# A change to a kernel

A Trainium2 kernel in Tile for eight cores. Each change is traced through the code before it is run; then its result is given, and at the end why.

## The inputs

From the reference program:

~~~python
kernel_name = 'mk_prb_d1_jaxref_r4_b4c94a'
~~~

The reference program's inputs, by name, type and shape, before any split over the cores:

~~~text
L0_attn_x: bfloat16 [4, 2048, 256]
L0_attn_Wq: bfloat16 [256, 256]
L0_attn_bq: bfloat16 [256]
L0_attn_Wk: bfloat16 [256, 256]
L0_attn_bk: bfloat16 [256]
L0_attn_Wv: bfloat16 [256, 256]
L0_attn_bv: bfloat16 [256]
L0_attn_Wp: bfloat16 [256, 256]
L0_attn_bp: bfloat16 [256]
L0_attn_bias_table: bfloat16 [499, 16]
L0_attn_temperature: bfloat16 [1]
L0_ffn_w1: bfloat16 [1024, 256]
L0_ffn_b1: bfloat16 [1024]
L0_ffn_w2: bfloat16 [256, 1024]
L0_ffn_b2: bfloat16 [256]
~~~

## The kernel

This version passes the check below.

~~~python
import numpy as np
import ml_dtypes
import concourse.bass as bass
import concourse.tile as tile
from concourse import mybir
from contextlib import ExitStack
FP = mybir.dt.float32
BF = mybir.dt.bfloat16
ALU = mybir.AluOpType
ACTF = mybir.ActivationFunctionType
AX = mybir.AxisListType
ET = mybir.EngineType
NTOK = 2048
EMB = 256
NH = 16
NHG = 4
NT = 16
WLEN = 768
SLOTS = 3
HEAD_KT = 4
QK_BOUND = 40.0
BUSY = 0
GUARD_ENGINES = [ET.PE, ET.Activation, ET.DVE]
BIAS_BOUND = 20.0
QB = [(0, 512), (512, 256), (768, 128), (896, 128)]
KORD = [0, 1, 2, 3, 4, 5, 8, 9, 10, 11, 12, 13, 6, 7, 14, 15]
BIAS = {(6, 0): 1, (7, 0): 0, (7, 1): 1, (14, 0): 3, (15, 0): 2, (15, 1): 3}
def input_shard_spec():
    return {"L0_attn_x": (("core_a", "core_b"), None, None)}
def kernel(tc, ins, outs):
    nc = tc.nc
    out = outs[0]
    pid = nc.partition_id()
    half = pid % 2
    ident_np = np.eye(128, dtype=np.float32).astype(ml_dtypes.bfloat16)
    ident_d = nc.inline_tensor(ident_np, name="ident_c")
    flip_d = nc.inline_tensor(np.ascontiguousarray(ident_np[::-1]), name="flip_c")
    scr = nc.dram_tensor("bias_scr", [NH, WLEN], BF)
    scr2 = nc.dram_tensor("bias_scr2", [NH, 512], BF)
    with ExitStack() as st:
        con = st.enter_context(tc.sbuf_pool(name="con", bufs=1))
        wk = st.enter_context(tc.sbuf_pool(name="wk", bufs=2))
        pp = st.enter_context(tc.sbuf_pool(name="pp", bufs=5))
        w1p = st.enter_context(tc.sbuf_pool(name="w1p", bufs=1))
        dr = st.enter_context(tc.tile_pool(name="dr", bufs=1, space=bass.MemoryType.DRAM))
        ps_s = st.enter_context(tc.psum_pool(name="ps_s", bufs=2))
        ps_a = st.enter_context(tc.psum_pool(name="ps_a", bufs=1))
        ps_m = st.enter_context(tc.psum_pool(name="ps_m", bufs=1))
        st.enter_context(tc.manual_schedule(engines={ET.Activation, ET.PE, ET.DVE, ET.Pool}))
        nc.scalar.preload_act_table_set("natural_log_exp_and_others")
        xo = con.tile([128, NT, EMB], BF, name="xo")
        xv = ins["L0_attn_x"][0].rearrange("(i two p) c -> two p i c", two=2, p=128)
        own = xv[bass.ds(half, 1)].rearrange("o p i c -> (o p) i c")
        oth = xv[bass.ds(1 - half, 1)].rearrange("o p i c -> (o p) i c")
        nc.sync.dma_start(out=xo[:, 0:2], in_=own[:, 0:2])
        nc.sync.dma_start(out=xo[:, 2:4], in_=own[:, 2:4])
        wraw = {}
        def load_w(nm, eng):
            t = con.tile([128, 2, EMB], BF, name="raw" + nm)
            eng.dma_start(out=t[:], in_=ins["L0_attn_" + nm].rearrange("(k p) c -> p k c", p=128))
            wraw[nm] = t
        load_w("Wk", nc.scalar)
        load_w("Wq", nc.scalar)
        ident = con.tile([128, 128], BF, name="ident")
        nc.scalar.dma_start(out=ident[:], in_=ident_d[:, :])
        brow = con.tile([1, 3, NH, 32], BF, name="brow")
        nc.gpsimd.memset(brow[:], 0.0)
        nc.gpsimd.memset(brow[:, 1, :, 16:17], 1.0)
        tmp1 = con.tile([128, 1], BF, name="tmp1")
        with nc.allow_non_contiguous_dma(reason="padded bias rows"):
            nc.scalar.dma_start(out=tmp1[:], in_=ins["L0_attn_temperature"][:].partition_broadcast(128))
            for k, nm in enumerate(("bq", "bk", "bv")):
                nc.sync.dma_start(out=brow[:, k, :, 0:16], in_=ins["L0_attn_" + nm].rearrange("(o h d) -> o h d", o=1, d=16))
            nc.sync.dma_start(out=xo[:, 4:8], in_=own[:, 4:8])
            load_w("Wv", nc.sync)
        nc.sync.dma_start(out=xo[:, 8:12], in_=oth[:, 0:4])
        tab = con.tile([128, 4, NH], BF, name="tab")
        tv = ins["L0_attn_bias_table"]
        nc.sync.dma_start(out=xo[:, 12:16], in_=oth[:, 4:8])
        flip = con.tile([128, 128], BF, name="flip")
        wpad = {}
        for nm in ("Wk", "Wq"):
            t = con.tile([128, 2, NH, 32], BF, name="pad" + nm)
            nc.gpsimd.memset(t[:], 0.0)
            wpad[nm] = t
        epsb = con.tile([128, 1], FP, name="epsb")
        nc.vector.memset(epsb[:], 1e-5)
        one1 = con.tile([1, 1], BF, name="one1")
        nc.vector.memset(one1[:], 1.0)
        ones = con.tile([128, 128], BF, name="ones")
        nc.vector.memset(ones[:], 1.0 / 1024.0)
        wz = con.tile([128, 512], BF, name="wz")
        nc.vector.memset(wz[:], 0.0)
        vt = con.tile([128, NT, NH, 32], BF, name="vt")
        nc.gpsimd.memset(vt[:, 0:4, :, 16:32], 1.0)
        nc.gpsimd.memset(vt[:, 4:16, :, 16:32], 1.0)
        wp_pad = con.tile([128, NHG, EMB], BF, name="wp_pad")
        w1n = con.tile([128, 8, EMB], BF, name="w1n")
        w2n = con.tile([128, 2, 1024], BF, name="w2n")
        bpb = con.tile([128, EMB], BF, name="bpb")
        b2b = con.tile([128, EMB], BF, name="b2b")
        b1b = con.tile([128, 8], BF, name="b1b")
        sc = con.tile([128, 1], FP, name="sc")
        bqk = con.tile([128, 3, NHG], FP, name="bqk")
        bqs = con.tile([128, NHG], FP, name="bqs")
        bv_b = con.tile([128, NHG], BF, name="bv_b")
        whl = con.tile([NH, WLEN], BF, name="whl")
        nc.gpsimd.memset(wp_pad[:], 0.0)
        nc.gpsimd.memset(tab[:], 0.0)
        nc.gpsimd.memset(whl[:], 0.0)
        def later_loads():
            nc.sync.dma_start(out=tab[:, 0:3, :], in_=tv[0:384, :].rearrange("(k p) h -> p k h", p=128))
            nc.sync.dma_start(out=tab[0:115, 3, :], in_=tv[384:499, :])
            nc.sync.dma_start(out=flip[:], in_=flip_d[:, :])
            nc.sync.dma_start(out=blk[:], in_=blk_d[:, :])
            nc.sync.dma_start(out=w1n[:], in_=ins["L0_ffn_w1"].rearrange("(t p) c -> p t c", p=128))
            nc.sync.dma_start(out=w2n[:], in_=ins["L0_ffn_w2"].rearrange("(t p) c -> p t c", p=128))
            wpv = ins["L0_attn_Wp"].rearrange("(g j d) c -> j d g c", j=4, d=16)
            for j in range(4):
                nc.sync.dma_start(out=wp_pad[32 * j:32 * j + 16, :, :], in_=wpv[j])
            nc.sync.dma_start(out=bpb[:], in_=ins["L0_attn_bp"][:].partition_broadcast(128))
            nc.sync.dma_start(out=b2b[:], in_=ins["L0_ffn_b2"][:].partition_broadcast(128))
            with nc.allow_non_contiguous_dma(reason="tiny"):
                nc.sync.dma_start(out=b1b[:], in_=ins["L0_ffn_b1"].rearrange("(t p) -> p t", p=128))
        mv = con.tile([128, NT, 2], FP, name="mv")
        rstd = con.tile([128, NT], FP, name="rstd")
        xnT = con.tile([128, 2, NTOK], BF, name="xnT")
        kT = con.tile([128, NHG, NTOK], BF, name="kT")
        qT = con.tile([128, NHG, 1024], BF, name="qT")
        xns = {}
        def stats(i0, n):
            bs = [wk.tile([128, 6], FP, name="bs%d" % k) for k in range(n)]
            for k in range(n):
                nc.vector.bn_stats(bs[k][:], xo[:, i0 + k, :])
                if k:
                    nc.vector.bn_aggr(mv[:, i0 + k - 1, :], bs[k - 1][:])
            nc.vector.bn_aggr(mv[:, i0 + n - 1, :], bs[n - 1][:])
        def ln_rstd(i0, n):
            s = slice(i0, i0 + n)
            nc.scalar.activation(rstd[:, s], mv[:, s, 1], ACTF.Ln, bias=epsb[:])
            nc.scalar.activation(rstd[:, s], rstd[:, s], ACTF.Exp, scale=-0.5)
        def ln_apply(c, zs, eng):
            if c not in xns:
                xns[c] = wk.tile([128, 4, EMB], BF, name="xn")
            for z in zs:
                i = 4 * c + z
                eng.tensor_scalar(xns[c][:, z, :], xo[:, i, :], mv[:, i, 0:1], rstd[:, i:i + 1], op0=ALU.subtract, op1=ALU.mult)
        def transp(c, h):
            pt = ps_m.tile([128, 2, 256], BF, name="M")
            for z in range(2):
                for k in range(2):
                    nc.tensor.transpose(pt[:, k, 128 * z:128 * z + 128], xns[c][:, 2 * h + z, 128 * k:128 * k + 128], ident[:])
            a = 512 * c + 256 * h
            nc.vector.tensor_copy(xnT[:, :, a:a + 256], pt[:])
        def proj_mm(p, nm, g, cs):
            for k in range(2):
                nc.tensor.matmul(p, wpad[nm][:, k, 4 * g:4 * g + 4, :].rearrange("p h d -> p (h d)"), xnT[:, k, cs], start=(k == 0), stop=(k == 1))
        def proj_k(g, a, w):
            p = ps_m.tile([128, w], FP, name="M")
            proj_mm(p[:], "Wk", g, slice(a, a + w))
            nc.vector.tensor_scalar_add(kT[:, g, a:a + w], p[:], bqk[:, 1, g:g + 1])
        def proj_q(g, a, w):
            p = ps_m.tile([128, w], FP, name="M")
            proj_mm(p[:], "Wq", g, slice(a, a + w))
            nc.vector.tensor_scalar(qT[:, g, a:a + w], p[:], bqk[:, 0, g:g + 1], sc[:], op0=ALU.add, op1=ALU.mult)
        def proj_v(i, n=1):
            p = ps_m.tile([128, n, EMB], FP, name="M")
            for z in range(n):
                for k in range(2):
                    nc.tensor.matmul(p[:, z, :], xnT[:, k, 128 * (i + z):128 * (i + z) + 128], wraw["Wv"][:, k, :], start=(k == 0), stop=(k == 1))
            nc.vector.tensor_copy(vt[:, i:i + n, :, 0:16], p[:].rearrange("p z (h d) -> p z h d", d=16))
        biasT = con.tile([128, 4, NH, 128], BF, name="biasT")
        t498 = con.tile([NH, 1], FP, name="t498")
        def bias_prep():
            pb = ps_m.tile([NH, 512], BF, name="M")
            for k in range(4):
                nc.tensor.transpose(pb[:, 128 * k:128 * k + 128], tab[:, k, :], ident[:])
            nc.vector.tensor_copy(t498[:], pb[:, 498:499])
            nc.vector.tensor_scalar(whl[:, 0:499], pb[:, 0:499], t498[:], sc[0:NH, :], op0=ALU.subtract, op1=ALU.mult)
            nc.sync.dma_start(out=scr[:, :], in_=whl[:])
            nc.sync.dma_start(out=scr2[:, :], in_=whl[:, bass.ds(half * 256, 512)])
            sa, sb = scr[:, :], scr2[:, :]
            for blk in range(4):
                if blk < 2:
                    src = bass.AP(sa.tensor, 128 * (1 + 2 * blk), [[1, 128], [WLEN, NH], [1, 128]])
                else:
                    src = bass.AP(sb.tensor, 256 * (blk - 2), [[1, 128], [512, NH], [1, 128]])
                nc.sync.dma_start(out=biasT[:, blk], in_=src)
        alpha1 = con.tile([128, 8], FP, name="alpha1")
        b1 = con.tile([128, 8], FP, name="b1")
        w1T = con.tile([128, 2, 1024], BF, name="w1T")
        w2T = con.tile([128, 8, EMB], BF, name="w2T")
        al2 = con.tile([128, EMB], FP, name="al2")
        hT = con.tile([128, 8, 1024], BF, name="hT")
        base = con.tile([128, 8, EMB], FP, name="base")
        cb = con.tile([128, EMB], FP, name="cb")
        sg = w1p.tile([128, 8, EMB], BF, name="sg")
        sl = w1p.tile([128, 8, EMB], BF, name="sl")
        w2r = w1p.tile([128, 8, EMB], BF, name="w2r")
        bvr = con.tile([128, NHG, 128], BF, name="bvr")
        def f_alpha(z):
            nc.vector.tensor_reduce(alpha1[:, z:z + 1], w1n[:, z, :], axis=AX.X, op=ALU.add, apply_absolute_value=True)
            if z == 7:
                nc.vector.tensor_scalar_mul(alpha1[:], alpha1[:], 1.0 / EMB)
                nc.vector.tensor_copy(b1[:], b1b[:])
        def f_sign(dst, src, z):
            s = slice(2 * z, 2 * z + 2)
            nc.vector.tensor_scalar(sg[:, s, :], src[:, s, :], 0.0, None, op0=ALU.is_gt)
            nc.vector.tensor_scalar(sl[:, s, :], src[:, s, :], 0.0, None, op0=ALU.is_lt)
            nc.vector.tensor_sub(dst[:, s, :], sg[:, s, :], sl[:, s, :])
        def f_w1t(q):
            pt = ps_m.tile([128, 2, 256], BF, name="M")
            for k in range(2):
                for t in range(2):
                    nc.tensor.transpose(pt[:, k, 128 * t:128 * t + 128], sg[:, 2 * q + t, 128 * k:128 * k + 128], ident[:])
            nc.vector.tensor_copy(w1T[:, :, 256 * q:256 * q + 256], pt[:])
        def f_w2t(q):
            pt = ps_m.tile([128, 2, EMB], BF, name="M")
            for t in range(2):
                for d in range(2):
                    nc.tensor.transpose(pt[:, t, 128 * d:128 * d + 128], w2n[:, d, 128 * (2 * q + t):128 * (2 * q + t) + 128], ident[:])
            nc.vector.tensor_copy(w2r[:, 2 * q:2 * q + 2, :], pt[:])
        def f_abs(z):
            s = slice(2 * z, 2 * z + 2)
            nc.vector.tensor_mul(sg[:, s, :], w2T[:, s, :], w2r[:, s, :])
        part = {}
        down_done = set()
        def piece(key, n, z, shape, mm, done):
            if z == 0:
                part[key] = ps_m.tile(shape, FP, name="M")
            mm(part[key], z)
            if z == n - 1:
                done(part.pop(key))
        def f_al2(z):
            def mm(p, z):
                for t in (2 * z, 2 * z + 1):
                    nc.tensor.matmul(p[:], ones[:], sg[:, t, :], start=(t == 0), stop=(t == 7))
            piece("al2", 4, z, [128, EMB], mm, lambda p: nc.vector.tensor_copy(al2[:], p[:]))
        def f_cb(z):
            def mm(p, z):
                for g in (2 * z, 2 * z + 1):
                    nc.tensor.matmul(p[:], bvr[:, g, :], wp_pad[:, g, :], start=(g == 0), stop=(g == NHG - 1))
            def done(p):
                nc.vector.tensor_add(cb[:], p[:], bpb[:])
                nc.vector.tensor_add(cb[:], cb[:], b2b[:])
                for i in range(8):
                    nc.gpsimd.tensor_tensor(base[:, i, :], xo[:, i, :], cb[:], op=ALU.add)
            piece("cb", 2, z, [128, EMB], mm, done)
        def f_up(t, small=False):
            if small:
                ps = [pool.tile([128, 1, 512], FP, name=nm) for pool, nm in ((ps_m, "M"), (ps_a, "acc"))]
            else:
                p = ps_s.tile([128, 2, 512], FP, name="S")
                ps = [p[:, 0:1, :], p[:, 1:2, :]]
            for c in range(2):
                for k in range(2):
                    nc.tensor.matmul(ps[c][:, 0, :], w1T[:, k, 128 * t:128 * t + 128], xnT[:, k, 512 * c:512 * c + 512], start=(k == 0), stop=(k == 1))
            hv = hT[:, t, :].rearrange("p (c f) -> p c f", c=2)
            for o, p in [(hv, p[:])] if not small else [(hv[:, c:c + 1, :], ps[c][:]) for c in range(2)]:
                nc.scalar.activation(o, p, ACTF.Gelu, bias=b1[:, t:t + 1], scale=alpha1[:, t:t + 1])
        def f_down(i, z):
            def mm(p, z):
                for t in range(3 * z, min(8, 3 * z + 3)):
                    nc.tensor.matmul(p[:], hT[:, t, 128 * i:128 * i + 128], w2T[:, t, :], start=(t == 0), stop=(t == 7))
            def done(p):
                down_done.add(i)
                yb = wk.tile([128, EMB], FP, name="yb")
                nc.vector.tensor_mul(yb[:], p[:], al2[:])
                nc.gpsimd.tensor_tensor(base[:, i, :], base[:, i, :], yb[:], op=ALU.add)
            piece("down", 3, z, [128, EMB], mm, done)
        attT = con.tile([128, NHG, 1024], BF, name="attT")
        ob = con.tile([128, 8, EMB], BF, name="ob")
        mask = [16 + (i % 16) for i in range(32)]
        accA = con.tile([128, NHG, 512], FP, name="accA")
        groups = [(0, g, 0, HEAD_KT) for g in range(NHG)]
        groups += [(bi, g, HEAD_KT if bi == 0 else 0, NT) for bi in range(len(QB)) for g in range(NHG)]
        units = []
        for bi, g, n0, n1 in groups:
            m = 512 // QB[bi][1]
            for kg in range(n0 // m, n1 // m):
                for j in range(4):
                    units.append((bi, g, n0, n1, kg, j))
        nb0 = NHG * NT * 4
        tiles = [units[i:min(i + SLOTS, nb0)] for i in range(0, nb0, SLOTS)]
        gelu_at = len(tiles)
        tiles += [units[i:i + SLOTS] for i in range(nb0, len(units), SLOTS)]
        state = {}
        fill = []
        ofill = []
        vfill = []
        blk_np = np.zeros((128, 4, 8), dtype=np.float32)
        for j in range(4):
            blk_np[32 * j:32 * j + 16, j] = 1.0
        blk_d = nc.inline_tensor(blk_np.reshape(128, 32).astype(ml_dtypes.bfloat16), name="blk_c")
        blk = con.tile([128, 32], BF, name="blk")
        nrm = con.tile([128, 2, NHG], BF, name="nrm")
        flag = con.tile([1, 1], mybir.dt.int32, name="flag")
        sqs = {}
        def g_sq(k, g):
            src = (kT, qT)[k][:, g, :]
            w = src.shape[-1]
            sqs[k, g] = wk.tile([128, 2048], BF, name="sq")
            nc.gpsimd.tensor_tensor(sqs[k, g][:, 0:w], src, src, op=ALU.mult)
        def g_norm(k, g):
            sq, w = sqs.pop((k, g)), (512, 256)[k]
            p = ps_m.tile([128, 512], FP, name="M")
            for c in range(4):
                nc.tensor.matmul(p[32 * c:32 * c + 32, 0:w], blk[:], sq[:, w * c:w * c + w], start=True, stop=True, tile_position=(0, 32 * c))
            nc.vector.tensor_reduce(nrm[:, k, g:g + 1], p[:, 0:w], axis=AX.X, op=ALU.max)
        def g_flag():
            p = ps_m.tile([NHG, 2, 128], BF, name="M")
            for k in range(2):
                nc.tensor.transpose(p[:, k, :], nrm[:, k, :], ident[:])
            mx = wk.tile([NHG, 2, 4], FP, name="mx")
            nc.vector.tensor_reduce(mx[:], p[:].rearrange("p k (c j r) -> p k j c r", c=4, r=8), axis=AX.XY, op=ALU.max)
            ok = wk.tile([NH, 8], BF, name="ok")
            nc.vector.memset(ok[:], 1.0)
            nc.vector.tensor_mul(mx[:, 0, :], mx[:, 0, :], mx[:, 1, :])
            nc.vector.tensor_scalar(ok[0:NHG, 0:4], mx[:, 0, :], QK_BOUND * QK_BOUND, None, op0=ALU.is_le)
            bm = wk.tile([NH, 1], FP, name="bm")
            nc.vector.tensor_reduce(bm[:], whl[:, 0:499], axis=AX.X, op=ALU.max, apply_absolute_value=True)
            nc.vector.tensor_scalar(ok[:, 4:5], bm[:], BIAS_BOUND, None, op0=ALU.is_le)
            pf = ps_m.tile([1, 1], FP, name="M")
            for j in range(4):
                nc.tensor.matmul(pf[:], ok[0:NHG, j:j + 1], ok[0:NHG, 5:6], start=(j == 0), stop=False)
            nc.tensor.matmul(pf[:], ok[:, 4:5], ok[:, 5:6], start=False, stop=True)
            nc.vector.tensor_copy(flag[:], pf[:])
        def true_max(scratch):
            for g in range(NHG):
                for i in range(8):
                    nm = wk.tile([128, 128], BF, name="nm")
                    nc.vector.memset(nm[:], 0.0)
                    for j in range(4):
                        r = slice(32 * j, 32 * j + 32)
                        mx2 = wk.tile([128, 2], FP, name="mx2")
                        for c in range(2):
                            S = scratch[c]
                            for d in range(2):
                                a = 1024 * c + 512 * d
                                nc.tensor.matmul(S[:, d, :], qT[r, g, 128 * i:128 * i + 128], kT[r, g, a:a + 512], start=True, stop=True, tile_position=(32 * j, 0))
                            for (kt, il), b in BIAS.items():
                                if il == i and kt // 8 == c:
                                    a = 128 * (kt % 4)
                                    nc.tensor.matmul(S[:, (kt // 4) % 2, a:a + 128], biasT[:, b, 4 * g + j, :], flip[:], start=False, stop=True, skip_group_check=True)
                            nc.vector.tensor_reduce(mx2[:, c:c + 1], S[:, 0:2, :].rearrange("p d k -> p (d k)"), axis=AX.X, op=ALU.max)
                        a = 32 * j + 16
                        nc.vector.tensor_tensor(mx2[:, 0:1], mx2[:, 0:1], mx2[:, 1:2], op=ALU.max)
                        nc.vector.tensor_scalar_mul(nm[:, a:a + 1], mx2[:, 0:1], -1.0)
                    pt = ps_m.tile([128, 128], BF, name="M")
                    nc.tensor.transpose(pt[:], nm[:], ident[:])
                    qs = qT[:, g, 128 * i:128 * i + 128]
                    nc.vector.tensor_add(qs, pt[:], qs)
        def redo_block0(scratch):
            true_max(scratch)
            redo.append(1)
            for t, tu in enumerate(tiles[:gelu_at]):
                P = emit_exp(tu, emit_S(tu, scratch[t % 2]))
                for key in sorted(set(u[:4] for u in tu), key=groups.index):
                    emit_AV(key, tu, P)
                    while vfill:
                        vfill.pop(0)()
            redo.pop()
            for k in range(2):
                emit_S(tiles[gelu_at + k], scratch[k])
        redo = []
        def norm_piece(bi, g, accs, den, a, w):
            q0, qw = QB[bi]
            nc.vector.reciprocal(den[:, a:a + w], den[:, a:a + w])
            nc.vector.tensor_mul(attT[:, g, q0 + a:q0 + a + w], accs[:, a:a + w], den[:, a:a + w])
            if g == NHG - 1 and a + w == qw and not redo:
                for i in range(q0 // 128, (q0 + qw) // 128):
                    for z in range(2):
                        ofill.append(lambda i=i, z=z: out_tile(i, z))
                ofill.append(lambda: send_block(bi))
        def out_tile(i, z):
            assert i in down_done
            def mm(p, z):
                for g in (2 * z, 2 * z + 1):
                    nc.tensor.matmul(p[:], attT[:, g, 128 * i:128 * i + 128], wp_pad[:, g, :], start=(g == 0), stop=(g == NHG - 1))
            piece("out", 2, z, [128, EMB], mm, lambda p: nc.vector.tensor_add(ob[:, i, :], p[:], base[:, i, :]))
        def send_block(bi):
            q0, qw = QB[bi]
            i0, n = q0 // 128, qw // 128
            last = bi == len(QB) - 1
            if last:
                every = con.tile([128, 8, EMB], BF, name="every%d" % bi)
                src, pat = ob[:, i0, :], "R p c -> S p R c"
            else:
                every = dr.tile([8, n, 128, EMB], BF, name="every%d" % bi)
                src, pat = ob[:, i0:i0 + n, :], "R p i c -> S R i p c"
            with tc.collective(replica_groups=[list(range(8))], shared_outs=[every[:]], sems=1) as cc:
                (recv,) = cc.sems
                inc = cc.remote_dma_broadcast_einops(every[:], src, remote_sem=recv, repeat=pat)
                cc.wait_inc(recv, inc, acquire=[every[:]])
            if last:
                ov = out.rearrange("b (i two p) c -> two i p b c", two=2, p=128)
                ev = every[:].rearrange("p (b two) c -> two p b c", two=2)
                for t, eng in enumerate((nc.sync, nc.scalar)):
                    eng.dma_start(out=ov[t, i0], in_=ev[t])
                return
            ov = out.rearrange("b (i two q r) c -> two i q b (r c)", two=2, q=16, r=8)
            ev = every[:].rearrange("(b two) i (q r) c -> two i q b (r c)", two=2, q=16)
            for t in range(2):
                for i in range(n):
                    nc.sync.dma_start(out=ov[t, i0 + i], in_=ev[t, i])
        def finish_head_group(key):
            bi, g, n0, n1 = key
            q0, qw = QB[bi]
            acc = state.pop(key)
            if n1 < NT:
                nc.vector.tensor_copy(accA[:, g, :], acc[:])
                return
            accs = wk.tile([128, 512], FP, name="accs")
            den = wk.tile([128, 512], FP, name="den")
            if n0 == 0:
                nc.vector.tensor_copy(accs[:, 0:qw], acc[:, 0:qw])
            else:
                nc.vector.tensor_add(accs[:], acc[:], accA[:, g, :])
            nc.vector.stream_shuffle(den[:, 0:qw], accs[:, 0:qw], mask)
            if bi == len(QB) - 1 and g == NHG - 1:
                for q in (vfill, ofill):
                    while q:
                        q.pop(0)()
                nc.scalar.activation(den[:, 0:qw], den[:, 0:qw], ACTF.Ln)
                nc.scalar.activation(den[:, 0:qw], den[:, 0:qw], ACTF.Exp, scale=-1.0)
                nc.vector.tensor_mul(attT[:, g, q0:q0 + qw], accs[:, 0:qw], den[:, 0:qw])
                for z in range(2):
                    out_tile(q0 // 128, z)
                send_block(bi)
                return
            for a in range(0, qw, 64):
                vfill.append(lambda a=a: norm_piece(bi, g, accs, den, a, 64))
        def emit_S(tu, S=None, busy=0):
            if S is None:
                S = ps_s.tile([128, SLOTS, 512], FP, name="S")
            if busy:
                nc.tensor.matmul(S[:, 0, 0:busy], ones[:], wz[:, 0:busy], start=True, stop=True)
            for z in range(4):
                for s, (bi, g, _, _, kg, j) in enumerate(tu):
                    q0, qw = QB[bi]
                    m = 512 // qw
                    if z >= m:
                        continue
                    r = slice(32 * j, 32 * j + 32)
                    kt = KORD[kg * m + z]
                    nc.tensor.matmul(S[:, s, z * qw:(z + 1) * qw], kT[r, g, 128 * kt:128 * kt + 128], qT[r, g, q0:q0 + qw], start=True, stop=True, tile_position=(32 * j, 0))
            for s, (bi, g, _, _, kg, j) in enumerate(tu):
                q0, qw = QB[bi]
                m = 512 // qw
                for z in range(m):
                    kt = KORD[kg * m + z]
                    for il in range(2):
                        if (kt, il) in BIAS and q0 <= 128 * il < q0 + qw:
                            a = z * qw + 128 * il - q0
                            nc.tensor.matmul(S[:, s, a:a + 128], flip[:], biasT[:, BIAS[(kt, il)], 4 * g + j, :], start=False, stop=True, skip_group_check=True)
            return S
        def emit_exp(tu, S):
            P = pp.tile([128, SLOTS, 512], BF, name="P")
            n = len(tu)
            nc.scalar.activation(P[:, 0:n, :], S[:, 0:n, :], ACTF.Exp)
            return P
        def emit_AV(key, tu, P):
            bi, g, n0, n1 = key
            q0, qw = QB[bi]
            m = 512 // qw
            if key not in state:
                state[key] = ps_a.tile([128, 512], FP, name="acc")
            acc = state[key]
            for z in range(m):
                for s, u in enumerate(tu):
                    if u[:4] != key:
                        continue
                    n, j = u[4] * m + z, u[5]
                    nc.tensor.matmul(acc[32 * j:32 * j + 32, 0:qw], vt[:, KORD[n], 4 * g + j, :], P[:, s, z * qw:(z + 1) * qw], start=(n == n0), stop=(n == n1 - 1), tile_position=(0, 32 * j))
            if any(u[:4] == key and u[4] == n1 // m - 1 and u[5] == 3 for u in tu):
                finish_head_group(key)
                return True
            return False
        def warm_up(n, w=512):
            for _ in range(n):
                nc.tensor.matmul(warm[:, 0:w], ones[:], wz[:, 0:w], start=True, stop=True)
        warm = ps_a.tile([128, 512], FP, name="acc")
        warm_up(15)
        for nm in ("Wk", "Wq"):
            nc.scalar.copy(wpad[nm][:, :, :, 0:16], wraw[nm][:].rearrange("p k (h d) -> p k h d", d=16))
        stats(0, 4)
        ln_rstd(0, 4)
        nc.vector.tensor_scalar(sc[:], tmp1[:], 0.1, 10.0, op0=ALU.max, op1=ALU.min)
        nc.vector.reciprocal(sc[:], sc[:])
        nc.vector.tensor_scalar_mul(sc[:], sc[:], 1.0 / 16.0)
        pbias = ps_m.tile([128, 3, NHG], FP, name="M")
        for k in range(3):
            for g in range(NHG):
                nc.tensor.matmul(pbias[:, k, g:g + 1], brow[:, k, 4 * g:4 * g + 4, :].rearrange("o h d -> o (h d)"), one1[:], start=True, stop=True)
        ln_apply(0, range(4), nc.vector)
        nc.vector.tensor_copy(bqk[:], pbias[:])
        nc.vector.tensor_copy(bv_b[:], pbias[:, 2, :])
        nc.vector.tensor_scalar_mul(bqs[:], bqk[:, 0, :], sc[:])
        pts = [ps_s.tile([128, 512], BF, name="S") for _ in range(2)]
        for z in range(4):
            for k in range(2):
                nc.tensor.transpose(pts[k][:, 128 * z:128 * z + 128], xns[0][:, z, 128 * k:128 * k + 128], ident[:])
        warm_up(2)
        nc.scalar.copy(xnT[:, 1, 0:512], pts[1][:])
        nc.vector.tensor_copy(xnT[:, 0, 0:512], pts[0][:])
        pq = [ps_s.tile([128, 256], FP, name="S") for _ in range(2)]
        pk = ps_m.tile([128, 512], FP, name="M")
        for k in range(2):
            for z in range(2):
                nc.tensor.matmul(pq[z][:], wpad["Wq"][:, k, 0:4, :].rearrange("p h d -> p (h d)"), xnT[:, k, 256 * z:256 * z + 256], start=(k == 0), stop=(k == 1))
        proj_mm(pk[:], "Wk", 0, slice(0, 512))
        warm_up(3)
        stats(4, 2)
        nc.scalar.activation(qT[:, 0, 0:256], pq[0][:], ACTF.Identity, bias=bqs[:, 0:1], scale=sc[:])
        nc.vector.tensor_scalar(qT[:, 0, 256:512], pq[1][:], bqk[:, 0, 0:1], sc[:], op0=ALU.add, op1=ALU.mult)
        nc.vector.tensor_scalar_add(kT[:, 0, 0:128], pk[:, 0:128], bqk[:, 1, 0:1])
        nc.scalar.activation(kT[:, 0, 128:512], pk[:, 128:512], ACTF.Identity, bias=bqk[:, 1, 0:1])
        stats(6, 2)
        later_loads()
        def V(i):
            return lambda: proj_v(i)
        def K(g, a):
            return lambda: proj_k(g, a, 256)
        def Q(g, a):
            return lambda: proj_q(g, a, 256)
        def T(c, h):
            return lambda: transp(c, h)
        def B(i, n):
            return lambda: stats(i, n)
        slot = {
            0: [lambda: proj_v(0, 2), lambda: ln_rstd(4, 4), lambda: ln_apply(1, range(4), nc.gpsimd), B(8, 1)],
            1: [lambda: proj_v(2, 2), B(9, 1)], 2: [Q(1, 0), B(10, 1)], 3: [Q(1, 256), B(11, 1)],
            4: [K(1, 0), B(12, 1)], 5: [T(1, 0), B(13, 1)], 6: [T(1, 1), B(14, 1)], 7: [K(1, 256), B(15, 1)],
            8: [lambda: proj_q(2, 0, 512)], 9: [K(2, 0), lambda: ln_rstd(8, 8)],
            10: [lambda: ln_apply(2, range(4), nc.gpsimd), lambda: ln_apply(3, range(4), nc.gpsimd), K(0, 512)],
            11: [K(0, 768)], 12: [K(2, 256)], 13: [lambda: proj_q(3, 0, 512)], 14: [K(3, 0)], 15: [V(4)],
            16: [V(5), bias_prep], 17: [K(3, 256)], 18: [T(2, 0)], 19: [T(2, 1)], 20: [K(0, 1024)], 21: [K(0, 1280)],
            22: [V(8)], 23: [V(9)], 24: [T(3, 0)], 25: [T(3, 1)], 26: [V(10)], 27: [K(0, 1536)], 28: [V(11)],
            29: [K(0, 1792)], 30: [V(12)], 31: [V(13)], 32: [V(6)], 33: [V(7)], 34: [V(14)], 35: [V(15)],
        }
        def kl(g):
            return [K(g, 256 * c) for c in range(2, 8)]
        def with_sq(fn, k, g):
            def run():
                fn()
                g_sq(k, g)
            return run
        def N(k, g):
            return lambda: g_norm(k, g)
        def klast(g):
            a = kl(g)
            return a[:-1] + [with_sq(a[-1], 0, g)]
        kl1 = klast(1)
        fill += [with_sq(kl1[0], 0, 0)] + kl1[1:] + [lambda q=q: f_w1t(q) for q in range(4)] + [N(0, 0)] + klast(2) + [N(0, 1)]
        fill += [lambda q=q: f_w2t(q) for q in range(4)] + klast(3) + [N(0, 2)]
        fill += [with_sq(lambda g=g, a=a: proj_q(g, a, 256), 1, g) if a > 512 else Q(g, a) for g in range(4) for a in (512, 768)]
        fill += [N(0, 3)] + [N(1, g) for g in range(4)] + [g_flag]
        late = [lambda z=z: f_al2(z) for z in range(4)] + [lambda z=z: f_cb(z) for z in range(2)]
        vfill += [lambda z=z: f_sign(sg, w1n, z) for z in range(4)]
        vlate = [lambda: nc.vector.tensor_copy(bvr[:], bv_b[:].unsqueeze(2).to_broadcast([128, NHG, 128]))] + [lambda z=z: f_alpha(z) for z in range(8)]
        vlate2 = [lambda z=z: f_sign(w2T, w2r, z) for z in range(4)] + [lambda z=z: f_abs(z) for z in range(4)]
        fill2 = late + [lambda i=i, z=z: f_down(i, z) for i in range(8) for z in range(3)]
        pend = []
        ready = []
        for t, tu in enumerate(tiles):
            if t == gelu_at:
                while fill:
                    fill.pop(0)()
                emit_AV(*pend.pop(0)[1:])
                f_up(0)
                while pend:
                    emit_AV(*pend.pop(0)[1:])
                for u in range(1, 7):
                    f_up(u)
                f_up(7, small=True)
                while vfill:
                    vfill.pop(0)()
                ready = [emit_S(tiles[gelu_at + k]) for k in range(2)]
                nc.scalar.preload_act_table_set("natural_log_exp_and_others")
                safe = nc.values_load(flag[:], engines=GUARD_ENGINES, min_val=0, max_val=2 * NH)
                with tc.If(safe < 4 * NHG + NH, preferred_fallthrough_block=False):
                    redo_block0(ready)
                fill += fill2
            S = ready.pop(0) if ready else emit_S(tu, busy=BUSY if (t < 36 or fill or ofill) else 0)
            P = emit_exp(tu, S)
            if t == 40:
                vfill += vlate
            if t == 54:
                vfill += vlate2
            closing = any(p[0] <= t - 2 and p[1] != pend[0][1] for p in pend) if pend else False
            if t >= 28 and vfill and not closing:
                vfill.pop(0)()
            done = False
            while pend and pend[0][0] <= t - 2 and not (done and pend[0][1] not in state):
                done = emit_AV(*pend.pop(0)[1:]) or done
            for fn in slot.get(t, []):
                fn()
            if t >= 36 and t not in (gelu_at, gelu_at + 1):
                first = [fill, ofill] if (len(fill) > 12 or "down" in part) else [ofill, fill]
                for q in first:
                    if q:
                        q.pop(0)()
                        break
            for key in sorted(set(u[:4] for u in tu), key=groups.index):
                pend.append((t, key, tu, P))
        while pend:
            emit_AV(*pend.pop(0)[1:])
            while vfill:
                vfill.pop(0)()
            while ofill:
                ofill.pop(0)()
~~~

## The check

Each version is built for the chip and then run in the instruction-level simulator with its race detector on. The run must end, and the outputs must be finite and agree with the reference within bounds. A version can fail by a data race, a semaphore race, a deadlock, NaN or inf, wrong values, a read of memory that it has not written, or a refusal by the build. The simulator fills memory that was never written with NaN and refuses most reads of bytes that still belong to an earlier tile. Tile gives a tile its slot at its first write; tiles of one tag take their slots in the order in which the code first writes them, while other ready work may be reordered; a deadlock over slots is found when the kernel is built.

## Change 1, to the kernel above

~~~diff
--- before.py
+++ after.py
@@ -19,7 +19,6 @@
 SLOTS = 3
 HEAD_KT = 4
 QK_BOUND = 40.0
-BUSY = 0
 GUARD_ENGINES = [ET.PE, ET.Activation, ET.DVE]
 BIAS_BOUND = 20.0
 QB = [(0, 512), (512, 256), (768, 128), (896, 128)]
@@ -41,6 +40,7 @@
         con = st.enter_context(tc.sbuf_pool(name="con", bufs=1))
         wk = st.enter_context(tc.sbuf_pool(name="wk", bufs=2))
         pp = st.enter_context(tc.sbuf_pool(name="pp", bufs=5))
+        sqp = st.enter_context(tc.sbuf_pool(name="sqp", bufs=3))
         w1p = st.enter_context(tc.sbuf_pool(name="w1p", bufs=1))
         dr = st.enter_context(tc.tile_pool(name="dr", bufs=1, space=bass.MemoryType.DRAM))
         ps_s = st.enter_context(tc.psum_pool(name="ps_s", bufs=2))
@@ -89,7 +89,7 @@
         nc.vector.memset(one1[:], 1.0)
         ones = con.tile([128, 128], BF, name="ones")
         nc.vector.memset(ones[:], 1.0 / 1024.0)
-        wz = con.tile([128, 512], BF, name="wz")
+        wz = pp.tile([128, 512], BF, name="P")
         nc.vector.memset(wz[:], 0.0)
         vt = con.tile([128, NT, NH, 32], BF, name="vt")
         nc.gpsimd.memset(vt[:, 0:4, :, 16:32], 1.0)
@@ -195,7 +195,6 @@
         base = con.tile([128, 8, EMB], FP, name="base")
         cb = con.tile([128, EMB], FP, name="cb")
         sg = w1p.tile([128, 8, EMB], BF, name="sg")
-        sl = w1p.tile([128, 8, EMB], BF, name="sl")
         w2r = w1p.tile([128, 8, EMB], BF, name="w2r")
         bvr = con.tile([128, NHG, 128], BF, name="bvr")
         def f_alpha(z):
@@ -205,9 +204,10 @@
                 nc.vector.tensor_copy(b1[:], b1b[:])
         def f_sign(dst, src, z):
             s = slice(2 * z, 2 * z + 2)
+            sl = wk.tile([128, 2, EMB], BF, name="sl")
             nc.vector.tensor_scalar(sg[:, s, :], src[:, s, :], 0.0, None, op0=ALU.is_gt)
-            nc.vector.tensor_scalar(sl[:, s, :], src[:, s, :], 0.0, None, op0=ALU.is_lt)
-            nc.vector.tensor_sub(dst[:, s, :], sg[:, s, :], sl[:, s, :])
+            nc.vector.tensor_scalar(sl[:], src[:, s, :], 0.0, None, op0=ALU.is_lt)
+            nc.vector.tensor_sub(dst[:, s, :], sg[:, s, :], sl[:])
         def f_w1t(q):
             pt = ps_m.tile([128, 2, 256], BF, name="M")
             for k in range(2):
@@ -299,7 +299,7 @@
         def g_sq(k, g):
             src = (kT, qT)[k][:, g, :]
             w = src.shape[-1]
-            sqs[k, g] = wk.tile([128, 2048], BF, name="sq")
+            sqs[k, g] = sqp.tile([128, 2048], BF, name="sq")
             nc.gpsimd.tensor_tensor(sqs[k, g][:, 0:w], src, src, op=ALU.mult)
         def g_norm(k, g):
             sq, w = sqs.pop((k, g)), (512, 256)[k]
@@ -307,23 +307,25 @@
             for c in range(4):
                 nc.tensor.matmul(p[32 * c:32 * c + 32, 0:w], blk[:], sq[:, w * c:w * c + w], start=True, stop=True, tile_position=(0, 32 * c))
             nc.vector.tensor_reduce(nrm[:, k, g:g + 1], p[:, 0:w], axis=AX.X, op=ALU.max)
-        def g_flag():
+        okf = con.tile([NH, 8], BF, name="okf")
+        def g_bias():
+            bm = wk.tile([NH, 1], FP, name="bm")
+            nc.vector.memset(okf[:], 1.0)
+            nc.vector.tensor_reduce(bm[:], whl[:, 0:499], axis=AX.X, op=ALU.max, apply_absolute_value=True)
+            nc.vector.tensor_scalar(okf[:, 4:5], bm[:], BIAS_BOUND, None, op0=ALU.is_le)
+        def g_heads():
             p = ps_m.tile([NHG, 2, 128], BF, name="M")
             for k in range(2):
                 nc.tensor.transpose(p[:, k, :], nrm[:, k, :], ident[:])
             mx = wk.tile([NHG, 2, 4], FP, name="mx")
             nc.vector.tensor_reduce(mx[:], p[:].rearrange("p k (c j r) -> p k j c r", c=4, r=8), axis=AX.XY, op=ALU.max)
-            ok = wk.tile([NH, 8], BF, name="ok")
-            nc.vector.memset(ok[:], 1.0)
             nc.vector.tensor_mul(mx[:, 0, :], mx[:, 0, :], mx[:, 1, :])
-            nc.vector.tensor_scalar(ok[0:NHG, 0:4], mx[:, 0, :], QK_BOUND * QK_BOUND, None, op0=ALU.is_le)
-            bm = wk.tile([NH, 1], FP, name="bm")
-            nc.vector.tensor_reduce(bm[:], whl[:, 0:499], axis=AX.X, op=ALU.max, apply_absolute_value=True)
-            nc.vector.tensor_scalar(ok[:, 4:5], bm[:], BIAS_BOUND, None, op0=ALU.is_le)
+            nc.vector.tensor_scalar(okf[0:NHG, 0:4], mx[:, 0, :], QK_BOUND * QK_BOUND, None, op0=ALU.is_le)
+        def g_flag():
             pf = ps_m.tile([1, 1], FP, name="M")
             for j in range(4):
-                nc.tensor.matmul(pf[:], ok[0:NHG, j:j + 1], ok[0:NHG, 5:6], start=(j == 0), stop=False)
-            nc.tensor.matmul(pf[:], ok[:, 4:5], ok[:, 5:6], start=False, stop=True)
+                nc.tensor.matmul(pf[:], okf[0:NHG, j:j + 1], okf[0:NHG, 5:6], start=(j == 0), stop=False)
+            nc.tensor.matmul(pf[:], okf[:, 4:5], okf[:, 5:6], start=False, stop=True)
             nc.vector.tensor_copy(flag[:], pf[:])
         def true_max(scratch):
             for g in range(NHG):
@@ -430,11 +432,9 @@
                 return
             for a in range(0, qw, 64):
                 vfill.append(lambda a=a: norm_piece(bi, g, accs, den, a, 64))
-        def emit_S(tu, S=None, busy=0):
+        def emit_S(tu, S=None):
             if S is None:
                 S = ps_s.tile([128, SLOTS, 512], FP, name="S")
-            if busy:
-                nc.tensor.matmul(S[:, 0, 0:busy], ones[:], wz[:, 0:busy], start=True, stop=True)
             for z in range(4):
                 for s, (bi, g, _, _, kg, j) in enumerate(tu):
                     q0, qw = QB[bi]
@@ -553,13 +553,15 @@
         kl1 = klast(1)
         fill += [with_sq(kl1[0], 0, 0)] + kl1[1:] + [lambda q=q: f_w1t(q) for q in range(4)] + [N(0, 0)] + klast(2) + [N(0, 1)]
         fill += [lambda q=q: f_w2t(q) for q in range(4)] + klast(3) + [N(0, 2)]
-        fill += [with_sq(lambda g=g, a=a: proj_q(g, a, 256), 1, g) if a > 512 else Q(g, a) for g in range(4) for a in (512, 768)]
-        fill += [N(0, 3)] + [N(1, g) for g in range(4)] + [g_flag]
+        def QS(g):
+            return with_sq(Q(g, 768), 1, g)
         late = [lambda z=z: f_al2(z) for z in range(4)] + [lambda z=z: f_cb(z) for z in range(2)]
+        fill += [Q(0, 512), QS(0), Q(1, 512), QS(1), N(0, 3), Q(2, 512), QS(2), N(1, 0), Q(3, 512), QS(3), N(1, 1)]
+        fill += late[0:2] + [N(1, 2)] + late[2:4] + [N(1, 3), late[4], g_heads, late[5], g_flag]
         vfill += [lambda z=z: f_sign(sg, w1n, z) for z in range(4)]
-        vlate = [lambda: nc.vector.tensor_copy(bvr[:], bv_b[:].unsqueeze(2).to_broadcast([128, NHG, 128]))] + [lambda z=z: f_alpha(z) for z in range(8)]
+        vlate = [g_bias] + [lambda: nc.vector.tensor_copy(bvr[:], bv_b[:].unsqueeze(2).to_broadcast([128, NHG, 128]))] + [lambda z=z: f_alpha(z) for z in range(8)]
         vlate2 = [lambda z=z: f_sign(w2T, w2r, z) for z in range(4)] + [lambda z=z: f_abs(z) for z in range(4)]
-        fill2 = late + [lambda i=i, z=z: f_down(i, z) for i in range(8) for z in range(3)]
+        fill2 = [lambda i=i, z=z: f_down(i, z) for i in range(8) for z in range(3)]
         pend = []
         ready = []
         for t, tu in enumerate(tiles):
@@ -581,7 +583,7 @@
                 with tc.If(safe < 4 * NHG + NH, preferred_fallthrough_block=False):
                     redo_block0(ready)
                 fill += fill2
-            S = ready.pop(0) if ready else emit_S(tu, busy=BUSY if (t < 36 or fill or ofill) else 0)
+            S = ready.pop(0) if ready else emit_S(tu)
             P = emit_exp(tu, S)
             if t == 40:
                 vfill += vlate
~~~

### Trace

1. Hunks in order.
 - `BUSY` is removed.
 - Pool `sqp` is added with `bufs=3`.
 - `wz` moves from `con` to `pp`, under tag `P`.
 - `sl` moves from `w1p` (8 x 256) to a `wk` tile of 2 x 256.
 - `f_sign` writes and reads `sl[:]`.
 - `sq` moves from `wk` (2 slots) to `sqp` (3 slots).
 - `g_flag` is split into `g_bias`, `g_heads` and `g_flag`, with `okf` in `con` as shared state.
 - `emit_S` loses `busy`.
 - The tail of `fill` is re-ordered. The six `late` items (al2 and cb pieces, PSUM tag `M`) move from `fill2` into `fill`, with `N(1,2)`, `N(1,3)`, `g_heads` and `g_flag` among them.
 - `g_bias` heads `vlate`.

2. `BUSY` and `busy`: the constant was 0, so the guarded matmul was never emitted. The one call that passed `busy=` is changed, and the remaining calls pass at most `S`. Nothing is left dangling.

3. `wz` under tag `P`. It is written by `nc.vector.memset(wz[:], 0.0)` and read only by `warm_up`. The last call is `warm_up(3)`, ahead of the tile loop. The slot is sized for [128, 3, 512]. P tiles come later, the fifth and later ones reusing slots, and the wz readers are already earlier on PE. Does anything read wz afterwards? The only other reader was the removed busy matmul. Closed.

4. Space, in bytes per partition with 32-byte rounding.
 - `con` large tiles: xo 8192, raw 3072, ident 256, brow 3072, tab 128, flip 256, pads 4096, ones 256, vt 16384, wp_pad 2048, w1n and w2n 8192, bpb and b2b 1024, whl 1536, xnT 8192, kT 16384, qT 8192, biasT 16384, w1T and w2T 8192, al2 1024, hT 16384, base 8192, cb 1024, bvr 1024, attT 8192, ob 4096, accA 8192, every3 4096. Sum 158080.
 - `con` small tiles, okf included: 736. Total for `con` 158816.
 - `wk`: bs 128, xn 2048, sl 1024, yb 1024, mx, bm and mx2 96, nm 256, accs and den 4096. That is 8672, twice 17344.
 - `pp` 15360, `sqp` 12288, `w1p` 8192.
 - Total 212000, against the roughly 208 KiB (212992) that the Trainium skill's SBUF page calls usable.
 It fits by about 1 KB, provided nothing unseen takes more.

5. `sl` in `wk`: each `f_sign` call writes it with `is_lt` and reads it in the `tensor_sub` right after, all on DVE. Two slots suffice and Tile supplies the waits. All 512 elements are written before they are read.

6. `sq` with three slots. Around the new tail, the live squares are (0,3) from `klast(3)`, then (1,0) from `QS(0)` and (1,1) from `QS(1)`: three. `N(0,3)` then frees one before `QS(2)` takes it, and `N(1,0)` frees one before `QS(3)`. At no point does a fourth write precede the needed release.

7. `okf`: `g_bias` memsets all 16 x 8, then writes column 4. It enters `vfill` at t = 40, after `bias_prep` at t = 16 wrote `whl`. `g_heads` writes rows 0:4, columns 0:4. `g_flag` reads columns 0:6 afterwards. Every byte read has a writer, provided `g_bias` is popped before the `g_heads` trip found in step 8.

8. The trips of `fill`. `nb0` = 4*16*4 = 256, so `gelu_at` = ceil(256/3) = 86. Before the new tail there are 18 items up to `N(0,1)`, then 4 + 6 + 1, giving 29. The Q/QS/N line adds 11, giving 40. One item is popped per tile from t = 36, and `ofill` is empty in block 0 until its last group is normalised. So `f_al2(0)` comes at t = 76, `f_al2(1)` at 77, `N(1,2)` at 78, `f_al2(2)` and `f_al2(3)` at 79 and 80, `N(1,3)` at 81, `f_cb(0)` at 82, `g_heads` at 83, `f_cb(1)` at 84 and `g_flag` at 85.

9. Is `sg` already `w2T * w2r` at t = 76? From about t = 39 `vfill` holds 8 norm pieces of group 0, then the 10 items of `vlate`, which last to about t = 57. Next come the 8 items of `vlate2`, to about 65 or a few tiles later for `closing`. The norm pieces of group 1 are appended near t = 55, behind `vlate2`. `f_abs` therefore precedes `f_al2(0)`, and `g_bias` and `bvr` precede their users. Values would be right.

10. Now PSUM tag `M`. The pool is `ps_m = ... bufs=1`, so there is one slot. `piece` does `if z == 0: part[key] = ps_m.tile(shape, FP, name="M")` and calls `done` only at `z == n - 1`. For al2, n = 4: the tile takes the slot at the matmuls of t = 76, and its last accessor is the `tensor_copy(al2[:], p[:])` at t = 80. Does anything take `M` between? At t = 78 `g_norm(1, 2)` runs `p = ps_m.tile([128, 512], FP, name="M")` and issues four matmuls into it.

11. Those matmuls need the slot, which is released only after all accessors of the al2 tile. Two of these are the matmul pairs of `f_al2(2)` and `f_al2(3)`, and another is the copy behind them. PE is listed in `tc.manual_schedule(engines={... ET.PE ...})`, so its order is the code's, and those matmuls stand behind `g_norm`'s on PE. `g_norm` waits for the release, and the release waits for matmuls queued after `g_norm`. No other slot exists: `ps_s` takes 2 x 3 banks, `ps_a` one and `ps_m` one, making all 8.

12. Could some path drain the al2 pieces earlier? `fill.pop(0)()` takes items strictly in list order, and the drain at `gelu_at` keeps that order. In the earlier list the `late` items stood consecutively, and with more than 12 items in `fill` they kept ahead of `ofill`. No line reorders them here. The cycle stands on every schedule.

13. The same pattern recurs with cb: `f_cb(0)` opens an `M` tile at t = 82, `g_heads` asks for `M` at t = 83, and `f_cb(1)` closes the tile only at t = 84. This is a second cycle, met later.

14. Weighing: space fits narrowly, and the values, `okf`, `wz`, `sl` and `sqp` all close. The single `M` slot is held across `N(1,2)`, giving a certain wait cycle among PE instructions in fixed order, which the builder finds when it assigns slots. The forecast is a deadlock at build, first at `N(1,2)` between the al2 pieces.

Verdict before the run: it deadlocks (chance of passing: 3 in 100).

### Result

The version deadlocked.

~~~text
concourse.bass_interp.DeadlockException: Deadlock detected!
Tile M_1634 (needed by I-1635, InstMatmult from kernel.py::308) is waiting for a slot of tag 'M' (without tag= or offset=, a tile's tag is its name) of pool 'ps_m' (bufs=1); all of that tag's slots are held by M_1607.
If the tiles on a line above must be live at the same time, raise bufs= for their tag or give some of them another tag.
Core 0, ins I-1636, InstMatmult from kernel.py::308 deadlocked waiting for instruction I-1635, InstMatmult from kernel.py::308 to start in instruction I-1636
Core 0, ins I-1637, InstMatmult from kernel.py::308 deadlocked waiting for instruction I-1635, InstMatmult from kernel.py::308 to start in instruction I-1637
Core 0, ins I-1639, InstTensorReduce from kernel.py::309 deadlocked waiting for instruction I-1636, InstMatmult from kernel.py::308 to complete in instruction I-1639
Core 0, ins I-1639, InstTensorReduce from kernel.py::309 deadlocked waiting for instruction I-1638, InstMatmult from kernel.py::308 to complete in instruction I-1639
Core 0, ins I-1639, InstTensorReduce from kernel.py::309 deadlocked waiting for instruction I-1637, Inst
~~~

## Trying a fix

Steps 10 and 11 found this: M_1634 is `g_norm(1, 2)`'s tile, needed by I-1635 at line 308; M_1607 is the al2 sum still open between `late[0:2]` and `late[2:4]`. Step 13's cb pair, split by `g_heads`, needs the same mending: both sums must run unbroken.

~~~diff
--- before.py
+++ after.py
@@ -558,5 +558,5 @@
         late = [lambda z=z: f_al2(z) for z in range(4)] + [lambda z=z: f_cb(z) for z in range(2)]
         fill += [Q(0, 512), QS(0), Q(1, 512), QS(1), N(0, 3), Q(2, 512), QS(2), N(1, 0), Q(3, 512), QS(3), N(1, 1)]
-        fill += late[0:2] + [N(1, 2)] + late[2:4] + [N(1, 3), late[4], g_heads, late[5], g_flag]
+        fill += [N(1, 2)] + late[0:4] + [N(1, 3)] + late[4:6] + [g_heads, g_flag]
         vfill += [lambda z=z: f_sign(sg, w1n, z) for z in range(4)]
         vlate = [g_bias] + [lambda: nc.vector.tensor_copy(bvr[:], bv_b[:].unsqueeze(2).to_broadcast([128, NHG, 128]))] + [lambda z=z: f_alpha(z) for z in range(8)]
~~~

Each sum now opens, fills and releases `M` before another item asks for it, and `N(1, 3)` still precedes `g_heads`. The list keeps ten items, so it still ends at t = 85. `f_al2(0)` moves to t = 77, after `f_abs`; `sq` slots are freed no later. The remaining risk is a fault the deadlock hid. That weighs little against a pass. Chance of passing: 90 in 100.

The patched version passed the check.

The run confirms that the patched order builds and passes, and that the space total fits; it was not run on a chip. The patch cures the fault, for the check's build. It gives up two separations that the change made, `N(1, 2)` inside al2 and `late[5]` between `g_heads` and `g_flag`. The cb half is mended too, but no run tested it alone. The message names no owner for M_1607, but al2's is the only `M` tile that the changed list leaves open while a `g_norm` runs.

## Why change 1 failed

The rule, from the code and the message: a tile of tag `M` keeps the only slot of `ps_m` until its last accessor, and with PE in `tc.manual_schedule` its matmuls follow code order. A sum spread over several `fill` items therefore admits no other `M` user between its pieces. In the original kernel the `late` items stood side by side at the head of `fill2`, whose 30 items kept them ahead of `ofill`; that protected them.

On a chip. The build stops while the instructions are being ordered, so no program exists and nothing reaches a chip.

The trace in hindsight. The forecast of a deadlock was right. Steps 10 and 11 decided it. The recount of step 8 holds: 18 + 11 + 11 = 40 items stand before `late[0:2]`. The total of 212000 bytes in step 4 also recounts; its proviso about unseen space is settled by the patched version, which keeps the same tiles and builds. The second cycle of step 13 was not reached by the failing run; the patched version does not have it, because `late[4:6]` stands whole before `g_heads`. That version also keeps the `wz`, `sl`, `sqp` and `okf` edits of steps 3 and 5 to 7, which passed together in the simulator.

To carry over. When work items are re-ordered in a queue and some accumulate into a tile that stays open over several items, check every item placed between the first and last piece for a tile of the same tag, and compare with `bufs`.
